# A change to a kernel

A Trainium2 kernel in raw Bass for eight cores. Each change is traced through the code before it is run; then its result is given, and at the end why.

## The inputs

From the reference program:

~~~python
kernel_name = 'mk_macaron_d1_jaxref_1024_02a5f0'
def setup_inputs(seed: int = 0):
    np.random.seed(seed)
    _w = jnp.asarray
    def _L0_attn_setup():
        import jax, jax.numpy as jnp
        import numpy as np
        D_MODEL = 1024
        N_HEADS = 16
        HEAD_DIM = D_MODEL // N_HEADS
        key = jax.random.key(seed)
        ks = jax.random.split(key, 9)
        B, T = (2, 2048)
        s = 1.0 / np.sqrt(D_MODEL)
        x = jax.random.normal(ks[0], (B, T, D_MODEL), dtype=jnp.float32)
        Wq = jax.random.uniform(ks[1], (D_MODEL, D_MODEL), jnp.float32, -s, s)
        bq = jax.random.uniform(ks[2], (D_MODEL,), jnp.float32, -s, s)
        Wk = jax.random.uniform(ks[3], (D_MODEL, D_MODEL), jnp.float32, -s, s)
        bk = jax.random.uniform(ks[4], (D_MODEL,), jnp.float32, -s, s)
        Wv = jax.random.uniform(ks[5], (D_MODEL, D_MODEL), jnp.float32, -s, s)
        bv = jax.random.uniform(ks[6], (D_MODEL,), jnp.float32, -s, s)
        Wp = jax.random.uniform(ks[7], (D_MODEL, D_MODEL), jnp.float32, -s, s)
        bp = jax.random.uniform(ks[8], (D_MODEL,), jnp.float32, -s, s)
        return {'x': x, 'Wq': Wq, 'bq': bq, 'Wk': Wk, 'bk': bk, 'Wv': Wv, 'bv': bv, 'Wp': Wp, 'bp': bp}
    _L0_attn_in = _L0_attn_setup()
    def _L0_ffn_setup():
        import jax, jax.numpy as jnp
        import numpy as np
        E = 8
        K = 2
        D = 1024
        B, N = (4, 4096)
        DC = 512
        key = jax.random.key(seed)
        ks = jax.random.split(key, 6)
        x = jax.random.normal(ks[0], (B, N, D), jnp.float32)
        cond = jax.random.normal(ks[1], (B, N, DC), jnp.float32)
        mask = jnp.ones((B, N), jnp.float32)
        W_shared = jax.random.normal(ks[2], (D, D), jnp.float32) * 0.02
        W_expert = jax.random.normal(ks[3], (D, D), jnp.float32) * 0.02
        W_gate = jax.random.normal(ks[4], (D, E - 1), jnp.float32) * 0.02
        bias = jnp.zeros((D,), jnp.float32)
        return dict(x=x, cond=cond, mask=mask, W_shared=W_shared, W_expert=W_expert, W_gate=W_gate, bias=bias)
    _L0_ffn_in = _L0_ffn_setup()
    _d = {
        "L0_attn_x": _L0_attn_in["x"],
        "L0_attn_Wq": _L0_attn_in["Wq"],
        "L0_attn_bq": _L0_attn_in["bq"],
        "L0_attn_Wk": _L0_attn_in["Wk"],
        "L0_attn_bk": _L0_attn_in["bk"],
        "L0_attn_Wv": _L0_attn_in["Wv"],
        "L0_attn_bv": _L0_attn_in["bv"],
        "L0_attn_Wp": _L0_attn_in["Wp"],
        "L0_attn_bp": _L0_attn_in["bp"],
        "L0_ffn_cond": _L0_ffn_in["cond"],
        "L0_ffn_mask": _L0_ffn_in["mask"],
        "L0_ffn_W_shared": _L0_ffn_in["W_shared"],
        "L0_ffn_W_expert": _L0_ffn_in["W_expert"],
        "L0_ffn_W_gate": _L0_ffn_in["W_gate"],
        "L0_ffn_bias": _L0_ffn_in["bias"],
    }
    _x0 = _d["L0_attn_x"]
    _d["L0_attn_x"] = jax.random.normal(jax.random.fold_in(jax.random.key(seed), 1), (16, 2048, 1024), dtype=_x0.dtype)
    del _x0
    return _d
~~~

## The kernel

This version passes the check below. Parts that the changes do not touch are left out, as marked.

~~~python
import contextlib
import numpy as np
import concourse.bass as bass
import concourse.mybir as mybir
from concourse.bass_utils import run_bass_kernel_spmd
F32 = mybir.dt.float32
BF16 = mybir.dt.bfloat16
AF = mybir.ActivationFunctionType
ALU = mybir.AluOpType
AX = mybir.AxisListType
D = 1024
SEQ = 2048
NSEQ = 2
NCHUNK = 8
NTILE = 32
DCN = 8
HPN = 8
EPS = 1e-5
SCALE = 0.125
BOUND = -0.55 * SCALE
# ... lines 21 to 26 left out
QUADS = [(i // 4, i % 4, hp, j, i * HPN + hp) for i in range(NCHUNK) for hp in range(HPN)
         for j in range(0, 4 * (i % 4) + 4, 2)]
NQUAD = len(QUADS)
NUNIT = NCHUNK * HPN
START = [0] * (NUNIT + 1)
DIAG = [0] * (NQUAD + 1)
# ... lines 33 to 39 stand in the diff
    _size = 512 + 1024 * (_u // HPN % 4 + 1)
    _best = None
    for _pos in [RING - _size, 0] + [e for _, e in LOC[-4:]]:
        if _pos + _size <= RING:
            _v = max([-1, _u - 4] + PRED[-1:] + [v for v in range(_u) if LOC[v][0] < _pos + _size and _pos < LOC[v][1]])
# ... lines 45 to 47 left out
    PRED.append(_best[0])
def is_end(k):
    return 0 <= k < NQUAD and k + 1 == START[QUADS[k][4] + 1]
def is_diag(k):
    return 0 <= k < NQUAD and DIAG[k + 1] > DIAG[k]
def k_off(c, j):
    return max(0, j - 4 * c) * 128
WSLOT = [j % 14 for j in range(32)] + [4, 5, 6, 7, 8, 9, 0, 1] + [7, 8, 9, 8, 9, 9, 14, 15]
WUSE = [sum(WSLOT[i] == WSLOT[j] for i in range(j)) for j in range(48)]
# ... lines 57 to 70 left out
def a_order():
    o = [("ld", n) for n in range(4)] + [("bl", 0)] + [("wl", j) for j in range(8)]
    o += [("ld", n) for n in range(4, 8)] + [("wl", j) for j in range(8, 14)]
    cast = list(range(16, 40))
# ... lines 75 to 199 left out
def c_order():
    o = []
    for i in range(NCHUNK):
        fs = ffn_order(1, i - 1) if i else []
        if i < 7:
# ... lines 205 to 208 left out
            if i == 1:
                first = [[("r", 2, 0)]] + [[("a", 2, n), ("xf", 2, n), ("t", 2, n)] for n in range(4)]
                first += [[], [("ga", 1, 0)], [("gb", 1, 0)]]
            else:
                first = [[], [("ga", 1, i - 1)], [("gb", 1, i - 1)]] if i else []
# ... lines 214 to 228 left out
        else:
            o += [("ga", 1, 6), ("gb", 1, 6)]
            half = fs.index(("f", 1, 25, 0))
# ... lines 232 to 245 left out
            o += [("t", 2, 31), ("ga", 1, 7)]
            o += [("gb", 1, 7)] + ffn_order(1, 7)
    return o
HEAVY = ("q", "k", "v", "f", "p")
DIRECT = NUNIT - 2
def loaded_by(i):
    return min(HPN * i + HPN, DIRECT) - 1
def step_cols(k):
# ... lines 254 to 355 stand in the diff
            u = stores.pop(0)[0]
            out.append(("os", u))
            stored.add(u)
# ... lines 359 to 369 stand in the diff
SHARED = {}
EARLY = [0] * 8
_uses = [0] * 8
# ... lines 373 to 391 stand in the diff
for _e in ORDER:
    if _e[0] == "a":
        XNUSE[_e] = len(XNUSE)
XNENTRY = {v: k for k, v in XNUSE.items()}
TDMA = {}
for _e in ORDER:
    if by_dma(_e):
        _m = XNUSE[("a",) + _e[1:]] % NXN
        TDMA[_e] = (_m, 1 + sum(v[0] == _m for v in TDMA.values()))
RCOUNT = {}
_n = [0, 0, 0]
for _e in ORDER:
    if _e[0] in ("r", "rt"):
        _n[_e[1]] += 1
        for _t in range(4) if _e[0] == "r" else [_e[2]]:
            RCOUNT[_e[1], 4 * _e[2] + _t if _e[0] == "r" else _t] = _n[_e[1]]
def x_home(n):
    return (n, 0) if n < 8 else ((n - 8) % NXA, (n - 8) // NXA + 1)
def qk_n(i, hp, is_k):
    return 16 * i + 8 * is_k + hp
def build_program():
# ... lines 413 to 428 left out
    qd = nc.dram_tensor("qd", [NSEQ, HPN, 128, SEQ], BF16, kind="Internal").ap()
# ... lines 430 to 432 left out
    with contextlib.ExitStack() as st:
        def sb(name, shape, dt):
            return st.enter_context(nc.sbuf_tensor(name, shape, dt))
        def sem(name):
            return st.enter_context(nc.semaphore(name))
        WF = sb("WF", [128, DCN, D], BF16)
        WP = sb("WP", [128, DCN, D], BF16)
        WQKV = sb("WQKV", [128, 3, DCN, D], BF16)
        WGT = sb("WGT", [128, DCN, 7], BF16)
        WGS = sb("WGS", [128, DCN, 7], F32)
        BQ = sb("BQ", [128, DCN], F32)
        BK = sb("BK", [128, DCN], F32)
# ... lines 445 to 450 left out
        SEL = sb("SEL", [128, 2, 128], BF16)
# ... lines 452 to 455 left out
        DSB = sb("DSB", [128, 2, 512], BF16)
# ... lines 457 to 461 left out
        XT2 = sb("XT2", [128, 2, DCN, 512], BF16)
# ... lines 463 to 468 left out
        RS = sb("RS", [128, 3, 2, 4], F32)
# ... lines 470 to 483 left out
        MB = sb("MB", [128, NCHUNK, 4, 2], F32)
        PS = st.enter_context(nc.psum_tensor("PS", [128, 8, 512], F32))
        S_BANK, O_BANK, D_BANK = 0, 4, 5
# ... lines 487 to 504 left out
        def xt(l, i):
            if l == 0 and i != 1:
                return XT1[:, :, :]
            return XT2[:, i % 2, :, :]
# ... lines 509 to 513 left out
        def otc(i):
            return XT1[:, :, :] if i % 2 == 0 else WQKV[:, 0, :, 0:512]
# ... lines 516 to 521 left out
        def ptile(k):
            if k % 3 < 2:
                return PT[:, k % 3, :, :]
            return ATT[:, RING:RING + 2048].rearrange("p (a f) -> p a f", a=4)
# ... lines 526 to 530 left out
        def sbank(e):
            return PS[:, SHARED[e][0], :]
# ... lines 533 to 539 left out
        d_x1 = [sem("d_x1%d" % i) for i in range(8)]
# ... lines 541 to 546 left out
        d_os = [sem("d_os%d" % i) for i in range(2)]
        d_ol = [sem("d_ol%d" % i) for i in range(2)]
        p_sh = [sem("p_sh%d" % i) for i in range(8)]
# ... lines 550 to 555 stand in the diff
        v_s = [sem("v_stats%d" % l) for l in range(3)]
        v_a = [sem("v_apply%d" % l) for l in range(3)]
        v_mk = sem("v_mask")
# ... lines 559 to 562 left out
        a_wc = sem("a_wcast")
        a_br = sem("a_brow")
        a_r = [sem("a_rstd%d" % l) for l in range(3)]
# ... lines 566 to 571 stand in the diff
        g_wc = sem("g_wcast")
        def filled(e, entry):
            b, m = SHARED[entry]
            e.wait_ge(p_sh[b], m + 1)
        def read_out(e, entry):
            b, m = SHARED[entry]
            e.wait_ge(r_sh[b], m + 1)
        def transposed(e, entry):
            if entry in TDMA:
                b, m = TDMA[entry]
                e.wait_ge(d_t[b], 16 * m)
            else:
                read_out(e, entry)
        def was_filled(instr, entry):
            instr.then_inc(p_sh[SHARED[entry][0]], 1)
        def was_read(instr, entry):
            instr.then_inc(r_sh[SHARED[entry][0]], 1)
# ... lines 589 to 600 left out
        def summed(e, j):
            e.wait_ge(v_ws, j + 1 - 2 * (j > 5) - (j - 3) * (3 < j < 6))
            if j > 3:
                e.wait_ge(g_ws, min(2, j - 3))
# ... lines 605 to 612 left out
        def cast(e, j):
            m = sum(p <= j for p in ON_POOL)
            if j - 15 - m:
                e.wait_ge(a_wc, j - 15 - m)
            if m:
                e.wait_ge(g_wc, m)
        def cast_piece(e, j, copy):
            w, dc = divmod(j - 16, 8)
# ... lines 621 to 625 left out
        def normalised_tile(e, entry):
# ... lines 627 to 629 left out
            if n and (entry in ON_ACT) != (("a", l, n - 1) in ON_ACT):
                e.wait_ge(v_a[l], n)
# ... lines 632 to 638 left out
        def store_qk(e, en):
            i, hp = en[1], en[2]
# ... lines 641 to 645 left out
        def store_v(e, en):
# ... lines 647 to 649 left out
            e.dma_start(out=vd[m // 16, :, :, m % 16, :].rearrange("h p f -> p h f"),
                        in_=VST[:, m % NVT, :].rearrange("p (h f) -> p h f", h=HPN)).then_inc(d_v[m % NVT], 16)
        def gpsimd_program(e):
# ... lines 653 to 680 left out
            for en in ORDER:
                if en[0] == "xf":
# ... lines 683 to 685 left out
                    e.wait_ge(v_a[l], m + 1)
# ... lines 687 to 709 left out
                elif en[0] == "bc":
# ... lines 711 to 721 left out
                    m.then_inc(g_ot, 1)
        G_CONST = 16
        def sync_program(e):
            for en in ORDER:
                if en[0] == "wl" and en[1] < 48:
# ... lines 727 to 730 left out
                    else:
                        dc = j % 8
# ... lines 733 to 735 left out
                    if j >= 46:
                        e.wait_ge(d_x1[j - 46], 16 * (x_home(j - 20)[1] + 1))
                        e.wait_ge(v_a[1], j - 19)
# ... lines 739 to 743 left out
                elif en[0] == "ld":
                    m = en[1]
                    b, use = x_home(m)
                    if use:
                        e.wait_ge(d_x1[b], 16 * use)
                        e.wait_ge(v_a[1], (m - 8 if use == 1 else m - NXA) + 1)
                    e.dma_start(out=xtile(0, m), in_=x_in[m * 128:(m + 1) * 128, :]).then_inc(d_xa[b], 16)
                elif en[0] == "sx":
# ... lines 752 to 754 left out
                    if l == 0:
                        e.dma_start(out=x1d[m], in_=xtile(0, m)).then_inc(d_x1[x_home(m)[0]], 16)
# ... lines 757 to 763 left out
                elif en[0] == "al":
                    u = en[1]
                    i, hp = divmod(u, HPN)
                    s, c = divmod(i, 4)
                    if hp == 0:
                        last = qk_n(i, HPN - 1, 1)
                        for b in range(NQK):
                            e.wait_ge(d_qk[b], 16 * ((last - b) // NQK + 1))
# ... lines 772 to 775 left out
                    if PRED[u] >= 0:
                        e.wait_ge(p_pv, START[PRED[u] + 1])
                    w = (c + 1) * 512
                    e.dma_start(out=qtile(u), in_=qd[s, hp, :, c * 512:w]).then_inc(d_al[u % 4], 16)
                    e.dma_start(out=ktile(u), in_=kd[s, hp, :, 0:w]).then_inc(d_al[u % 4], 16)
                    e.dma_start(out=vtile(u).rearrange("p (j f) -> p j f", f=128),
                                in_=vd[s, hp, :, 0:4 * c + 4, :]).then_inc(d_al[u % 4], 16)
                elif en[0] == "t" and en in TDMA:
                    l, n = en[1], en[2]
                    x = old_tile_free(e, en)
                    e.wait_ge(v_a[l], n + 1)
                    e.dma_start_transpose(out=x, in_=XN[:, XNUSE[("a", l, n)] % NXN, :]).then_inc(
                        d_t[TDMA[en][0]], 16)
                elif en[0] == "os" and en[1] < DIRECT:
                    u = en[1]
                    e.wait_ge(g_ot, u + 1)
                    e.dma_start(out=od[u // HPN, u % HPN], in_=OTT[:, u % 2, :]).then_inc(d_os[u % 2], 16)
                elif en[0] == "ol":
# ... lines 794 to 802 left out
                    e.dma_start(out=otc(i)[:, 0:hps, :],
                                in_=od[i, 0:hps].rearrange("h p f -> p h f")).then_inc(d_ol[i % 2], 16)
                elif en[0] == "xl":
                    m = en[1]
                    b, use = x_home(m)
                    e.wait_ge(d_x1[b], 16 * (use + 1))
                    if m < 2:
                        cast(e, 46 + m)
                    if m < NXA:
                        e.wait_ge(d_x1[m], 16 * 5)
                        e.wait_ge(v_a[1], NTILE)
                    elif m < NXC:
                        filled(e, ("v", NTILE - 1, 1))
# ... lines 816 to 818 left out
            for b in range(NXC):
                e.wait_ge(d_o[b], 16 * ((NTILE - 1 - b) // NXC + 1))
        def tensor_program(e):
            e.wait_ge(g_c, G_CONST)
            after = set()
            def bank_free(en):
                b, m = SHARED[en]
                if m:
                    e.wait_ge(r_sh[b], m)
                if en in ATTENDED and b < S_BANK + 4 and b not in after:
                    e.wait_ge(a_ex, 2 * NQUAD)
                elif en in ATTENDED and b in (O_BANK, D_BANK) and b not in after:
# ... lines 831 to 854 stand in the diff
                vv = vtile(u)
                e.wait_ge(a_ex, 2 * k + 2)
                if is_diag(k):
                    e.wait_ge(v_mk, DIAG[k + 1])
                if j == 0:
                    if u:
                        e.wait_ge(v_oe, u)
                    else:
                        e.wait_ge(r_sh[O_BANK], EARLY[O_BANK])
                for m in range(2):
                    off = k_off(c, j + m)
                    v = (j + m) * 128
                    for g in range(4):
                        e.matmul(PS[32 * g:32 * g + 32, O_BANK, off:512],
                                 vv[:, v + 32 * g:v + 32 * g + 32], ptile(k)[:, 2 * m + g // 2, off:512],
                                 start=(j + m == 0), stop=(j + m == end))
                for m in range(2):
                    off = k_off(c, j + m)
                    for h in range(2):
                        g = 2 * h + (m if c else 0)
                        i = e.matmul(PS[32 * g:32 * g + 32, D_BANK, off:512], ONES[:, 0:32],
                                     ptile(k)[:, 2 * m + h, off:512],
                                     start=(j == 0 and (m == 0 or c > 0)),
# ... lines 878 to 938 stand in the diff
                    r = XNUSE[("a", l, n)] % NXN
                    bank_free(en)
                    e.wait_ge(v_a[l], n + 1)
                    pv = sbank(en).bitcast(BF16)
                    for dc in range(DCN):
                        i = e.transpose(pv[:, dc * 128:(dc + 1) * 128],
                                        XN[:, r, dc * 128:(dc + 1) * 128], IDE[:, :])
                    was_filled(i, en)
                elif kind == "bb":
                    r, h = en[1], en[2]
                    bank_free(en)
                    e.wait_ge(a_br, r + 1)
                    was_filled(e.matmul(sbank(en), ONES[0:1, :], CASTS[r][:, h * 512:(h + 1) * 512],
                                        start=True, stop=True), en)
                elif kind == "ga":
                    l, i = en[1], en[2]
                    x = xt(2 * l, i)
                    bank_free(en)
                    if l == 0 and i == 0:
                        e.wait_ge(v_c, 2)
                    for t in range(4):
                        transposed(e, ("t", 2 * l, 4 * i + t))
                        for dc in range(DCN):
                            m = e.matmul(sbank(en)[:, t * 8:t * 8 + 7], x[:, dc, t * 128:(t + 1) * 128],
                                         WGT[:, dc, :], start=(dc == 0),
                                         stop=(dc == DCN - 1))
                    was_filled(m, en)
                elif kind == "n":
                    w, i = en[1], en[2]
                    bank_free(en)
                    e.wait_ge(g_sq, 16 * i + 8 * w + 8)
                    for hp in range(HPN):
                        a, b = hp % 4, hp // 4
                        m = e.matmul(sbank(en)[32 * a:32 * a + 32, :], BD[:, b, :], SQ[:, hp, :],
                                     start=(b == 0), stop=(b == 1))
                    was_filled(m, en)
                elif kind == "b2":
                    s = en[1]
                    bank_free(en)
                    e.wait_ge(v_dg, s + 1)
# ... lines 979 to 988 stand in the diff
                nonlocal nch
                instr.then_inc(v_ch, 1)
                nch += 1
                e.wait_ge(v_ch, nch)
            def half_stats(l, n, h):
                i, t = divmod(n, 4)
                b = n % 8
                m = e.bn_stats(BNS[:, b, 6 * h:6 * h + 6], xtile(l, n)[:, h * 512:(h + 1) * 512])
                if h:
                    step(m)
                    e.bn_aggr(MV[:, l, i % 2, t, :], BNS[:, b, :]).then_inc(v_s[l], 1)
            e.memset(PS[:, D_BANK, :], 0.0).then_inc(v_c, 1)
            for en in ORDER:
                kind = en[0]
                if kind == "st":
                    n = en[1]
                    e.wait_ge(d_xa[x_home(n)[0]], 16 * (x_home(n)[1] + 1))
                    half_stats(0, n, 0)
                    half_stats(0, n, 1)
                elif kind == "bc0":
                    e.wait_ge(d_g, 16)
                    e.tensor_copy(WGT[:, :, :], WGS[:, :, :]).then_inc(v_c, 1)
# ... lines 1011 to 1016 stand in the diff
                    filled(e, en)
                    x = old_tile_free(e, en)
                    was_read(e.tensor_copy(x, sbank(en).bitcast(BF16).rearrange("p (c f) -> p c f", c=DCN)), en)
                elif kind == "a" and en not in ON_ACT:
                    l, n = en[1], en[2]
                    i, t = divmod(n, 4)
                    xn = normalised_tile(e, en)
                    e.tensor_scalar(xn, xtile(l, n), MV[:, l, i % 2, t, 0:1],
                                    RS[:, l, i % 2, t:t + 1], ALU.subtract, ALU.mult).then_inc(v_a[l], 1)
                elif kind == "ga":
                    l, i = en[1], en[2]
                    filled(e, en)
                    g = sbank(en)[:, 0:32].rearrange("p (t g) -> p t g", g=8)[:, :, 0:7]
                    step(e.tensor_reduce(GM[:, :], g, axis=AX.X, op=ALU.max))
                    i = e.tensor_tensor(GD[:, :, 0:7], g, GM[:, :].unsqueeze(2).broadcast_to([128, 4, 7]),
                                        ALU.subtract)
                    was_read(i, en)
                elif kind == "gb":
# ... lines 1035 to 1037 left out
                    step(m)
                    step(e.tensor_tensor(GT[:, :], G8[:, :, 0:1].rearrange("p t o -> p (t o)"),
                                         G8[:, :, 1:2].rearrange("p t o -> p (t o)"), ALU.add))
                    step(e.reciprocal(GR[:, :], GT[:, :]))
                    step(e.scalar_tensor_tensor(GW[:, :, :], G8[:, :, 0:2], 0.5,
                                                GR[:, :].unsqueeze(2).broadcast_to([128, 4, 2]),
                                                ALU.mult, ALU.mult))
                    step(e.tensor_reduce(GG[:, en[2] % 2, :], GW[:, :, :], axis=AX.X, op=ALU.add))
                elif kind == "f":
                    l, n, h = en[1], en[2], en[3]
                    x = xtile(2 * l, n)[:, h * 512:(h + 1) * 512]
                    filled(e, en)
# ... lines 1050 to 1058 stand in the diff
                    if m == 0:
                        e.wait_ge(d_b, 16 * 4)
                    if m >= NQK:
                        e.wait_ge(d_qk[m % NQK], 16 * (m // NQK))
                        e.wait_ge(g_sq, m - NQK + 1)
                    filled(e, en)
                    bias = BQ if kind == "q" else BK
                    was_read(e.tensor_scalar(QKS[:, m % NQK, :], sbank(en), bias[:, hp:hp + 1], None, ALU.add), en)
                elif kind == "v":
# ... lines 1068 to 1070 left out
                    if n == 2 and h == 0:
                        read_out(e, ("bb", 2, 1))
                    if n == 0:
                        read_out(e, ("bb", 1, h))
                    filled(e, en)
                    was_read(e.tensor_tensor(VST[:, n % NVT, h * 512:(h + 1) * 512], sbank(en),
                                             BV[:, h * 512:(h + 1) * 512], ALU.add), en)
# ... lines 1078 to 1081 left out
                elif kind == "b1":
                    i = en[1]
                    read_out(e, ("n", 1, i))
                    step(e.tensor_reduce(NM[:, :], NQN[:, 1, i // 4 * 4:i + 1], axis=AX.X, op=ALU.max))
                    step(e.tensor_scalar(NV[:, :], NQN[:, 0, i:i + 1], NM[:, 0:1], BOUND, ALU.add, ALU.mult))
                    e.tensor_scalar(DG[:, :], IDE[:, :], NV[:, 0:1], None, ALU.mult).then_inc(v_dg, 1)
                elif kind == "b2":
                    filled(e, en)
                    i = e.tensor_reduce(MB[:, en[1], :, :],
                                        sbank(en)[:, 0:128].rearrange("p (a r) -> p a r", r=32)[:, :, 0:4].rearrange(
                                            "p a (b h) -> p a b h", h=2), axis=AX.X, op=ALU.min)
                    was_read(i, en)
                elif kind == "mk":
                    k = en[1]
                    c, j = QUADS[k][1], QUADS[k][3]
                    e.wait_ge(a_ex, 2 * k + 2)
                    p = diagonal(ptile(k), k_off(c, j))
                    tri = TRI[:, :].unsqueeze(1).unsqueeze(1).broadcast_to([128, 2, 2, 128])
                    e.tensor_tensor(p, p, tri, ALU.mult).then_inc(v_mk, 1)
                elif kind == "oe":
                    u = en[1]
# ... lines 1103 to 1109 stand in the diff
                    n, h = en[1], en[2]
                    x = xtile(2, n)[:, h * 512:(h + 1) * 512]
# ... lines 1112 to 1119 stand in the diff
                kind = en[0]
                if kind == "bl":
                    e.dma_start(out=ROWS[0], in_=b_f).then_inc(d_f, 16)
                    e.dma_start(out=WGS[:, :, :], in_=wg).then_inc(d_g, 16)
# ... lines 1124 to 1127 left out
                elif kind == "br":
# ... lines 1129 to 1132 left out
                    else:
                        e.wait_ge(d_f, 16)
                        e.activation(CASTS[0], ROWS[0], AF.Copy, scale=0.5).then_inc(a_br, 1)
                elif kind == "bb":
                    r, h = en[1], en[2]
                    filled(e, en)
# ... lines 1139 to 1143 left out
                elif en in ON_ACT:
# ... lines 1145 to 1147 left out
                    e.activation(xn, xtile(l, n), AF.Identity, bias=NMR[:, t:t + 1],
                                 scale=RS[:, l, i % 2, t:t + 1]).then_inc(v_a[l], 1)
# ... lines 1150 to 1155 left out
                elif kind == "r":
                    l, i = en[1], en[2]
                    e.wait_ge(v_s[l], 4 * i + 4)
                    e.activation(LV[:, l, :], MV[:, l, i % 2, :, 1:2].rearrange("p t o -> p (t o)"),
                                 AF.Ln, bias=EPSC).then_inc(a_ch, 1)
                    nch += 1
                    e.wait_ge(a_ch, nch)
                    e.activation(RS[:, l, i % 2, :], LV[:, l, :], AF.Exp, scale=-0.5).then_inc(a_r[l], 1)
                elif kind == "rt":
                    l, n = en[1], en[2]
                    i, t = divmod(n, 4)
                    e.wait_ge(v_s[l], n + 1)
                    e.activation(LV[:, l, t:t + 1], MV[:, l, i % 2, t, 1:2],
                                 AF.Ln, bias=EPSC).then_inc(a_ch, 1)
                    nch += 1
                    norm = ("a", l, n) in ON_ACT
                    if norm:
                        e.activation(NGM[:, t:t + 1], MV[:, l, i % 2, t, 0:1], AF.Copy, scale=-1.0).then_inc(a_ch, 1)
                        nch += 1
                    e.wait_ge(a_ch, nch)
                    e.activation(RS[:, l, i % 2, t:t + 1], LV[:, l, t:t + 1], AF.Exp, scale=-0.5).then_inc(a_r[l], 1)
                    if norm:
                        e.wait_ge(a_r[l], RCOUNT[l, n])
                        e.activation(NMR[:, t:t + 1], NGM[:, t:t + 1], AF.Copy,
                                     scale=RS[:, l, i % 2, t:t + 1]).then_inc(a_ch, 1)
                        nch += 1
                        e.wait_ge(a_ch, nch)
# ... lines 1183 to 1213 stand in the diff
            block.tensor(tensor_program)
            block.vector(vector_program)
            block.scalar(scalar_program)
            block.sync(sync_program)
# ... lines 1218 to 1252 left out
~~~

## The check

Each version is built for the chip and then run in the instruction-level simulator with its race detector on. The run must end, and the outputs must be finite and agree with the reference within bounds. A version can fail by a data race, a semaphore race, a deadlock, NaN or inf, wrong values, a read of memory that it has not written, or a refusal by the build. The simulator fills memory that was never written with NaN and refuses most reads of bytes that still belong to an earlier tile. The race detector takes semaphore waits and drains, with what follows from them, as order. Queue order serves between TensorE's matmuls and transposes, except in the row-tile case below; on another engine it does not order a compute instruction's write after an earlier compute instruction's read, whatever the distance. It also counts as data races, when nothing orders them, two engines on one PSUM bank and 32-partition quadrant, reads included; two matmuls from different row tiles of one tiling mode into one bank and quadrant; and two Pool instructions in which different Q7 cores both read or both write the same 16 partitions, the cores being counted from each operand's start partition. A wait on an engine's compute instruction covers its earlier compute instructions. Most reads of SBUF or PSUM bytes last written under another tensor's name are refused, padding included.

## Change 1, to the kernel above

~~~diff
--- before.py
+++ after.py
@@ -33,7 +33,7 @@
 for _k, _q in enumerate(QUADS):
     START[_q[4] + 1] = _k + 1
     DIAG[_k + 1] = DIAG[_k] + (_q[3] >= 4 * _q[1])
-LAG = 2
+NPT = 3
 RING = 10240
 LOC, PRED = [], []
 for _u in range(NUNIT):
@@ -254,102 +254,58 @@
     c, j = QUADS[k][1], QUADS[k][3]
     return [512 - k_off(c, j + m) for m in range(2)]
 def valued(k):
-    if k >= NQUAD:
-        return [k - LAG]
-    m = k - START[QUADS[k][4]]
-    if m < 2:
-        return [k - LAG] if k >= LAG else []
-    return [] if m % 2 else [k - LAG, k - LAG + 1]
+    return [k - 2, k - 1] if k >= 2 else []
 def scalar_work(k):
     w = sum(250 + 1.68 * n for n in step_cols(k)) if k < NQUAD else 0
-    return w + 1230 * is_end(k - LAG - 1)
+    return w + 1230 * is_end(k)
 def tensor_work(k):
-    n = 0.42 * sum(step_cols(k)) if k < NQUAD else 0
-    v = valued(k)
-    return 240 + n + 120 * bool(v) + 0.62 * sum(sum(step_cols(q)) for q in v)
+    return 190 + 1.05 * sum(step_cols(k)) if k < NQUAD else 0
 MATMUL = 213
 NDC = 8
+def follow(e):
+    if e[0] == "f" and e[1] == 0 and e[2] >= 8:
+        return [("hs", 1, e[2], e[3])]
+    if e[0] == "p":
+        return [("hs", 2, e[1], e[2])]
+    return []
+def feeds(light, e):
+    if light[0] == "ol":
+        return e[0] == "p" and e[1] // 4 == light[1]
+    if light[0] != "t":
+        return False
+    if e[0] == "f":
+        return light[1] == 2 * e[1] and light[2] == e[2]
+    return e[0] in ("q", "k", "v") and light[1] == 1 and light[2] // 4 == (e[1] // 4 if e[0] == "v" else e[1])
 def make_order():
     other = a_order() + c_order()
+    heavy = [e[0] in HEAVY for e in other]
+    first = other.index(("v", 3, 1))
+    last = len(other)
+    left = LEFT
+    while left:
+        last -= 1
+        left -= heavy[last]
+    total = sum(heavy[first + 1:last])
+    ready = [sum(heavy[first + 1:other.index(("v", 4 * i + 3, 1)) + 1]) + 6 for i in range(NCHUNK)]
     out = []
-    k = avail = before = loaded = 0
+    pos = k = avail = before = loaded = ended = p = hold = wait = pend = 0
+    credit = 0.0
     stored = set()
+    ends, stores = [], []
+    split = None
     def loads():
         nonlocal loaded
-        while loaded < NUNIT and START[loaded + 1] <= avail and START[PRED[loaded] + 1] <= max(0, k - LAG):
+        while loaded < NUNIT and START[loaded + 1] <= avail and PRED[loaded] < ended:
             out.append(("al", loaded))
             loaded += 1
-    heavy = [e[0] in HEAVY for e in other]
-    first = other.index(("v", 3, 1))
-    end = len(other) - 1
-    left = 26
-    while left:
-        left -= heavy[end]
-        end -= 1
-    total = sum(heavy[first + 1:end + 1])
-    ready = [sum(heavy[first + 1:other.index(("v", 4 * i + 3, 1)) + 1]) + 6 for i in range(NCHUNK)]
-    elapsed = need = 0
-    ends, stores = [], []
-    p = hold = wait = pend = 0
-    def step():
-        nonlocal k, elapsed, need
-        out.append(("qd", k))
-        v = k - LAG
-        if is_end(v):
-            out.append(("oe", QUADS[v][4]))
-            ends.append(QUADS[v][4])
-        if is_diag(k - 1):
-            out.append(("mk", k - 1))
-        elapsed = tensor_work(k) + min(max(0, elapsed - need), 500)
-        need = 2500
-        if k < NQUAD:
-            slow = 0
-            for i in range(QUADS[k][4] // HPN, NCHUNK):
-                until = ready[i + 1] if i + 1 < NCHUNK else total
-                todo = range(k, START[HPN * (i + 1)])
-                ahead = max(1, until - p) * NDC * MATMUL + sum(tensor_work(q) for q in todo)
-                slow = max(slow, ahead / sum(scalar_work(q) for q in todo))
-            need = scalar_work(k) * slow
-        k += 1
-        loads()
-    def spread():
-        u = ends.pop(0)
-        out.append(("bc", u))
-        stores.append([u, 2])
-    for n, e in enumerate(other):
-        if e[0] == "ol":
-            while loaded_by(e[1]) not in stored:
-                if ends:
-                    spread()
-                elif stores:
-                    u = stores.pop(0)[0]
-                    out.append(("os", u))
-                    stored.add(u)
-                else:
-                    step()
-        if e[0] == "pt" or not heavy[n]:
-            out.append(e)
-            continue
-        if n > first:
-            p += 1
-            hold -= 1
-            wait -= 1
-            if wait == 0:
-                avail = pend
-                loads()
-            for m in range(NDC):
-                free = NQUAD <= k < NQUAD + LAG or k < avail and (hold < 0 or k < before)
-                if ends:
-                    if not m and elapsed >= 2400 and (not free or elapsed + 4 * MATMUL >= need):
-                        spread()
-                        if free:
-                            step()
-                elif free and elapsed >= need and m not in (1, NDC - 1):
-                    if m:
-                        out.append(("pt", e, m))
-                    step()
-                elapsed += MATMUL
-        out.append(e)
+    def counted(e):
+        nonlocal p, hold, wait, avail, pend, before
+        p += 1
+        hold -= 1
+        wait -= 1
+        if wait == 0:
+            avail = pend
+            loads()
         for s in stores:
             s[1] -= 1
         while stores and stores[0][1] <= 0:
@@ -359,11 +315,121 @@
         if e[0] == "v" and e[1] % 4 == 3 and e[2] == 1:
             pend, wait = START[HPN * (e[1] // 4) + HPN], 2 if e[1] > 3 else 5
             hold, before = wait + 4, START[HPN * (e[1] // 4)]
-    while ends or stores:
-        if ends:
-            spread()
-        out.append(("os", stores.pop(0)[0]))
+    def single():
+        nonlocal pos
+        e = other[pos]
+        pos += 1
+        out.append(e)
+        out.extend(follow(e))
+        if pos > first:
+            counted(e)
+    def pair():
+        n = pos + 1
+        while n < last and not heavy[n]:
+            n += 1
+        if n >= last or any(feeds(t, other[n]) for t in other[pos + 1:n]):
+            return None
+        return other[pos], other[pos + 1:n], other[n]
+    def free():
+        return k == NQUAD or k < avail and (hold < 0 or k < before)
+    def spread():
+        while ends:
+            u = ends.pop(0)
+            out.append(("bc", u))
+            stores.append([u, 4])
+    def cycle(half):
+        nonlocal k, pos, split, ended
+        if is_diag(k - 2):
+            out.append(("mk", k - 2))
+        out.extend([("sc", k - 1, 0), ("sc", k - 1, 1)])
+        now = split
+        if not now:
+            now = pair()
+            out.append(("half", now[0], now[2], 0, NDC))
+        if k < NQUAD:
+            out.append(("sc", k, 0))
+        if is_diag(k - 1):
+            out.append(("mk", k - 1))
+        if split or not half:
+            out.append(("half", now[0], now[2], 1, NDC // 2))
+        if k < NQUAD:
+            out.append(("sc", k, 1))
+        if split or not half:
+            out.append(("half", now[0], now[2], 1, NDC))
+        spread()
+        out.append(("vl", k))
+        if split or not half:
+            x, between, y = now
+            pos += 2 + len(between)
+            if y[0] == "f" and any(t[0] == "gb" for t in between):
+                out.extend([x] + between + [y] + follow(x) + follow(y))
+            else:
+                out.extend([x, y] + follow(x) + follow(y) + between)
+        if is_end(k - 1):
+            out.append(("oe", ended))
+            ends.append(ended)
+            ended += 1
+        loads()
+        if split or not half:
+            counted(x)
+            counted(y)
+            split = None
+        else:
+            split = now
+        k += 2
+    def pace():
+        slow = 0
+        for i in range(QUADS[min(k, NQUAD - 1)][4] // HPN, NCHUNK):
+            until = ready[i + 1] if i + 1 < NCHUNK else total
+            todo = range(k - 1, START[HPN * (i + 1)])
+            ahead = max(1, until - p) * NDC * MATMUL + sum(tensor_work(q) for q in todo)
+            slow = max(slow, ahead / max(1, sum(scalar_work(q) for q in todo)))
+        return slow * (scalar_work(k - 1) + scalar_work(k)) - tensor_work(k - 1) - tensor_work(k)
+    while pos < len(other):
+        e = other[pos]
+        if not heavy[pos]:
+            if e[0] == "ol":
+                while loaded_by(e[1]) not in stored:
+                    if ends:
+                        spread()
+                    u = stores.pop(0)[0]
+                    out.append(("os", u))
+                    stored.add(u)
+            out.append(e)
+            pos += 1
+            continue
+        if pos <= first or pos >= last or k > NQUAD:
+            single()
+            if pos >= last and ends:
+                spread()
+            continue
+        if k == 0 and free():
+            out.extend([("sc", 0, 0), ("sc", 0, 1)])
+            k = 2
+            single()
+            continue
+        if not free():
+            single()
+            continue
+        if split:
+            cycle(True)
+            credit = 0.0
+            continue
+        due = pace() + credit
+        if not pair() or due > 2.5 * NDC * MATMUL:
+            credit -= NDC * MATMUL
+            single()
+        elif due < 1.5 * NDC * MATMUL and k < NQUAD:
+            cycle(True)
+            credit = 0.0
+        else:
+            cycle(False)
+            credit = max(-0.0, due - 2 * NDC * MATMUL)
+    assert k > NQUAD and not ends
+    for u, _ in stores:
+        out.append(("os", u))
     return out
+LEFT = 22
 ORDER = make_order()
 def by_dma(e):
     return e[0] == "t" and (e[1], e[2] // 4) not in ((0, 0), (0, 1), (1, 0), (2, NCHUNK - 1))
@@ -373,19 +439,30 @@
 _banks = (6, 7, 0, 1, 2, 3, 4)
 _turn = 0
 for _e in ORDER:
-    if _e[0] == "pt":
-        _e = _e[1]
-    if _e == ("qd", 0):
+    if _e == ("sc", 0, 0):
         EARLY = list(_uses)
         _banks = (6, 7)
     elif _e == ("oe", NUNIT - 1):
-        _banks = (6, 7, 0, 1, 2, 3, 4, 5)
-    if _e[0] in ("bb", "t", "ga", "f", "q", "k", "v", "n", "b2", "bc", "p") and not by_dma(_e) and _e not in SHARED:
-        _b = _banks[_turn % len(_banks)]
-        _turn += 1
-        SHARED[_e] = (_b, _uses[_b])
-        _uses[_b] += 1
+        _banks = (6, 7, 1, 2, 3, 4, 5)
+    for _h in _e[1:3] if _e[0] == "half" else [_e]:
+        if _h[0] == "pt":
+            _h = _h[1]
+        if _h[0] in ("bb", "t", "ga", "f", "q", "k", "v", "n", "b2", "p") and not by_dma(_h) and _h not in SHARED:
+            _b = _banks[_turn % len(_banks)]
+            _turn += 1
+            SHARED[_h] = (_b, _uses[_b])
+            _uses[_b] += 1
 ATTENDED = {_e for _e in ORDER[ORDER.index(("oe", NUNIT - 1)):] if _e in SHARED}
+SPREAD_AT = {}
+SPREAD_BY = [0] * (NQUAD + 1)
+_n = _k = 0
+for _e in ORDER:
+    if _e[0] == "bc":
+        SPREAD_AT[_e[1]] = _k
+        _n += 1
+    elif _e[0] == "sc" and _e[2] == 0:
+        _k = _e[1]
+        SPREAD_BY[_k] = _n
 ON_DVE = {("t", 0, 4), ("t", 0, 5)} | {("t", 1, _n) for _n in range(4)}
 ON_ACT = {("a", 0, _n) for _n in range(4, 8)} | {("a", 1, _n) for _n in range(3)}
 XNUSE = {}
@@ -550,6 +627,7 @@
         r_sh = [sem("r_sh%d" % i) for i in range(8)]
         p_qk = sem("p_scores")
         p_pv = sem("p_values")
+        p_bc = sem("p_spread")
         v_ch = sem("v_chain")
         v_ws = sem("v_wsum")
         g_ws = sem("g_wsum")
@@ -566,6 +644,7 @@
         a_ge = sem("a_gate")
         a_ex = sem("a_exp")
         a_rc = sem("a_recip")
+        a_ln = sem("a_logsum")
         g_b = [sem("g_bias0"), sem("g_biasp"), sem("g_bias2")]
         g_sq = sem("g_square")
         g_ot = sem("g_ot")
@@ -831,24 +910,25 @@
                     e.wait_ge(v_oe, NUNIT)
                 if en in ATTENDED:
                     after.add(b)
-            def scores(k):
+            def scores(k, m):
                 s, c, hp, j, u = QUADS[k]
                 q, kk = qtile(u), ktile(u)
-                if k == START[u]:
+                if k == START[u] and m == 0:
                     e.wait_ge(d_al[u % 4], 48 * (u // 4 + 1))
-                for m in range(2):
-                    off = k_off(c, j + m)
-                    if k:
-                        e.wait_ge(a_ex, 2 * (k - 1) + m + 1)
-                    else:
-                        for h in range(2):
-                            e.wait_ge(r_sh[S_BANK + 2 * m + h], EARLY[S_BANK + 2 * m + h])
+                off = k_off(c, j + m)
+                if k:
+                    e.wait_ge(a_ex, 2 * (k - 1) + m + 1)
+                    if m == 0 and SPREAD_BY[k] > SPREAD_BY[k - 1]:
+                        e.wait_ge(a_ln, SPREAD_BY[k])
+                else:
                     for h in range(2):
-                        i = e.matmul(PS[:, S_BANK + 2 * m + h, off:512],
-                                     kk[64 * h:64 * h + 64, (j + m) * 128:(j + m + 1) * 128],
-                                     q[64 * h:64 * h + 64, off:512],
-                                     start=True, stop=True)
-                    i.then_inc(p_qk, 1)
+                        e.wait_ge(r_sh[S_BANK + 2 * m + h], EARLY[S_BANK + 2 * m + h])
+                for h in range(2):
+                    i = e.matmul(PS[:, S_BANK + 2 * m + h, off:512],
+                                 kk[64 * h:64 * h + 64, (j + m) * 128:(j + m + 1) * 128],
+                                 q[64 * h:64 * h + 64, off:512],
+                                 start=True, stop=True)
+                i.then_inc(p_qk, 1)
             def values(k):
                 s, c, hp, j, u = QUADS[k]
                 end = 4 * c + 3
@@ -878,61 +958,77 @@
                                      stop=(j + m >= end - (1 if c else 0)))
                 i.then_inc(p_pv, 1)
             done = {}
+            def begin(en):
+                bank_free(en)
+                if en[0] in ("q", "k"):
+                    if en[2] == 0:
+                        for t in range(4):
+                            transposed(e, ("t", 1, 4 * en[1] + t))
+                        if en[1] == 0:
+                            cast(e, 31 if en[0] == "k" else 23)
+                elif en[0] == "v" and en[1:] == (0, 0):
+                    cast(e, 39)
+                elif en[0] == "p":
+                    i, t = divmod(en[1], 4)
+                    if t == 0 and en[2] == 0:
+                        e.wait_ge(d_ol[i % 2], 16 * (i // 2 + 1))
+                    if en[1:] == (0, 0):
+                        cast(e, 47)
+            def operands(en, dc):
+                if en[0] in ("q", "k"):
+                    i, hp = en[1], en[2]
+                    return WQKV[:, int(en[0] == "k"), dc, hp * 128:(hp + 1) * 128], XT2[:, i % 2, dc, :]
+                n, h = en[-2], en[-1]
+                i, t = divmod(n, 4)
+                if en[0] == "f":
+                    return xt(2 * en[1], i)[:, dc, t * 128:(t + 1) * 128], WF[:, dc, h * 512:(h + 1) * 512]
+                if en[0] == "v":
+                    return XT2[:, i % 2, dc, t * 128:(t + 1) * 128], WQKV[:, 2, dc, h * 512:(h + 1) * 512]
+                return otc(i)[:, dc, t * 128:(t + 1) * 128], WP[:, dc, h * 512:(h + 1) * 512]
             def product(en, upto):
-                kind = en[0]
-                begin = done.get(en, 0)
+                start = done.get(en, 0)
                 done[en] = upto
-                if not begin:
-                    bank_free(en)
-                if kind in ("q", "k"):
-                    i, hp = en[1], en[2]
-                    w = int(kind == "k")
-                    if not begin and hp == 0:
-                        for t in range(4):
-                            transposed(e, ("t", 1, 4 * i + t))
-                        if i == 0:
-                            cast(e, 31 if w else 23)
-                else:
-                    n, h = en[-2], en[-1]
-                    i, t = divmod(n, 4)
-                if kind == "v" and n == 0 and h == 0 and not begin:
-                    cast(e, 39)
-                if kind == "p" and not begin:
-                    if t == 0 and h == 0:
-                        e.wait_ge(d_ol[i % 2], 16 * (i // 2 + 1))
-                    if n == 0 and h == 0:
-                        cast(e, 47)
-                for dc in range(begin, upto):
-                    if kind == "f":
-                        if en[1] == 0 and n == 0 and dc % 2 == 0:
-                            summed(e, 4 * h + dc // 2)
-                        a = xt(2 * en[1], i)[:, dc, t * 128:(t + 1) * 128]
-                        b = WF[:, dc, h * 512:(h + 1) * 512]
-                    elif kind == "v":
-                        a = XT2[:, i % 2, dc, t * 128:(t + 1) * 128]
-                        b = WQKV[:, 2, dc, h * 512:(h + 1) * 512]
-                    elif kind == "p":
-                        if n == NTILE - 4 and h == 0 and dc >= DIRECT % HPN:
-                            e.wait_ge(g_ot, NUNIT + dc - HPN + 1)
-                        a = otc(i)[:, dc, t * 128:(t + 1) * 128]
-                        b = WP[:, dc, h * 512:(h + 1) * 512]
-                    else:
-                        a = WQKV[:, w, dc, hp * 128:(hp + 1) * 128]
-                        b = XT2[:, i % 2, dc, :]
+                if not start:
+                    begin(en)
+                for dc in range(start, upto):
+                    if en[0:3] == ("f", 0, 0) and dc % 2 == 0:
+                        summed(e, 4 * en[3] + dc // 2)
+                    if en == ("p", NTILE - 4, 0) and dc >= DIRECT % HPN:
+                        e.wait_ge(g_ot, NUNIT + dc - HPN + 1)
+                    a, b = operands(en, dc)
                     m = e.matmul(sbank(en), a, b, start=(dc == 0), stop=(dc == DCN - 1))
                 if upto == DCN:
                     was_filled(m, en)
+            def halves(x, y, phase, upto):
+                start = done.get((x, phase), 0)
+                done[x, phase] = upto
+                done[x] = done[y] = DCN
+                if not phase and not start:
+                    begin(x)
+                    begin(y)
+                upper, lower = (x, y) if not phase else (y, x)
+                for dc in range(start, upto):
+                    a, b = operands(upper, dc)
+                    m = e.matmul(sbank(upper), a[0:64], b[0:64], start=(phase == 0 and dc == 0),
+                                 stop=(phase == 1 and dc == DCN - 1))
+                    a, b = operands(lower, dc)
+                    n = e.matmul(sbank(lower), a[64:128], b[64:128], start=(phase == 0 and dc == 0),
+                                 stop=(phase == 1 and dc == DCN - 1))
+                if phase and upto == DCN:
+                    was_filled(m, y)
+                    was_filled(n, x)
             for en in ORDER:
                 kind = en[0]
-                if kind == "qd":
-                    k = en[1]
-                    if k < NQUAD:
-                        scores(k)
-                    for v in valued(k):
+                if kind == "sc":
+                    scores(en[1], en[2])
+                elif kind == "vl":
+                    for v in valued(en[1]):
                         values(v)
+                elif kind == "half":
+                    halves(*en[1:])
                 elif kind == "pt":
                     product(en[1], en[2])
-                elif kind in HEAVY:
+                elif kind in HEAVY and done.get(en) != DCN:
                     product(en, DCN)
                 elif kind == "t" and en not in TDMA:
                     l, n = en[1], en[2]
@@ -979,10 +1075,15 @@
                     was_filled(e.matmul(sbank(en)[:, 0:128], ONES[:, :], DG[:, :], start=True, stop=True), en)
                 elif kind == "bc":
                     u = en[1]
-                    bank_free(en)
+                    e.wait_ge(a_ex, 2 * SPREAD_AT[u] + 1)
+                    if u:
+                        e.wait_ge(a_ln, u)
                     e.wait_ge(v_ds, u + 1)
-                    was_filled(e.matmul(sbank(en), SEL[:, 0 if u // HPN % 4 else 1, :], DSB[:, u % 2, :],
-                                        start=True, stop=True), en)
+                    for g in range(4):
+                        i = e.matmul(PS[32 * g:32 * g + 32, S_BANK, :],
+                                     SEL[:, 0 if u // HPN % 4 else 1, 32 * g:32 * g + 32], DSB[:, u % 2, :],
+                                     start=True, stop=True)
+                    i.then_inc(p_bc, 1)
         def vector_program(e):
             nch = 0
             def step(instr):
@@ -1011,6 +1112,10 @@
                 elif kind == "s1":
                     read_out(e, ("f", 0) + en[1:])
                     half_stats(1, en[1], en[2])
+                elif kind == "hs":
+                    l, n, h = en[1:]
+                    read_out(e, ("f", 0, n, h) if l == 1 else ("p", n, h))
+                    half_stats(l, n, h)
                 elif kind == "ws" and en[1] not in (4, 5):
                     sum_pieces(e, en[1]).then_inc(v_ws, 1)
                 elif kind == "t" and en in ON_DVE:
@@ -1050,9 +1155,6 @@
                     e.wait_ge(g_b[2 * l], n + 1)
                     i = e.scalar_tensor_tensor(x, sbank(en), GG[:, n // 4 % 2, n % 4:n % 4 + 1], x, ALU.mult, ALU.add)
                     was_read(i, en)
-                    if l == 0 and n >= 8:
-                        read_out(e, en)
-                        half_stats(1, n, h)
                 elif kind in ("q", "k"):
                     i, hp = en[1], en[2]
                     m = qk_n(i, hp, kind == "k")
@@ -1103,7 +1205,7 @@
                     e.wait_ge(p_pv, START[u + 1])
                     if u >= 2:
                         e.wait_ge(g_ot, u - 1)
-                        filled(e, ("bc", u - 2))
+                        e.wait_ge(p_bc, u - 1)
                     e.tensor_copy(DSB[:, u % 2, :], PS[:, D_BANK, :]).then_inc(v_ds, 1)
                     e.tensor_copy(OS[:, u % 2, :], PS[:, O_BANK, :]).then_inc(v_oe, 1)
                 elif kind == "p":
@@ -1112,8 +1214,6 @@
                     filled(e, en)
                     e.wait_ge(g_b[1], n + 1)
                     was_read(e.tensor_tensor(x, x, sbank(en), ALU.add), en)
-                    read_out(e, en)
-                    half_stats(2, n, h)
         def scalar_program(e):
             nch = 0
             for en in ORDER:
@@ -1183,31 +1283,30 @@
                 elif kind == "ga":
                     read_out(e, en)
                     e.activation(GE[:, :, 0:7], GD[:, :, 0:7], AF.Exp).then_inc(a_ge, 1)
-                elif kind == "qd" and en[1] < NQUAD:
-                    k = en[1]
+                elif kind == "sc":
+                    k, m = en[1:]
                     s, c, hp, j, u = QUADS[k]
-                    if k == START[u // HPN * HPN]:
+                    if k == START[u // HPN * HPN] and m == 0:
                         read_out(e, ("b2", u // HPN))
-                    for m in range(2):
-                        off = k_off(c, j + m)
-                        e.wait_ge(p_qk, 2 * k + m + 1)
-                        if k == 0:
-                            e.wait_ge(v_a[1], 8)
-                            e.wait_ge(d_x1[6], 16)
-                            e.wait_ge(d_x1[7], 16)
-                        if k > LAG:
-                            e.wait_ge(p_pv, k - LAG)
-                        e.activation(ptile(k)[:, 2 * m:2 * m + 2, off:512],
-                                     PS[:, S_BANK + 2 * m:S_BANK + 2 * m + 2, off:512], AF.Exp,
-                                     bias=MB[:, u // HPN, hp % 4, hp // 4:hp // 4 + 1], scale=SCALE).then_inc(a_ex, 1)
+                    off = k_off(c, j + m)
+                    e.wait_ge(p_qk, 2 * k + m + 1)
+                    if k == 0 and m == 0:
+                        e.wait_ge(v_a[1], 8)
+                        e.wait_ge(d_x1[6], 16)
+                        e.wait_ge(d_x1[7], 16)
+                    if k >= NPT:
+                        e.wait_ge(p_pv, k - NPT + 1)
+                    e.activation(ptile(k)[:, 2 * m:2 * m + 2, off:512],
+                                 PS[:, S_BANK + 2 * m:S_BANK + 2 * m + 2, off:512], AF.Exp,
+                                 bias=MB[:, u // HPN, hp % 4, hp // 4:hp // 4 + 1], scale=SCALE).then_inc(a_ex, 1)
                 elif kind == "bc":
                     u = en[1]
-                    filled(e, en)
+                    e.wait_ge(p_bc, u + 1)
                     if u >= 2:
                         e.wait_ge(g_ot, u - 1)
                     rr = RR[:, u % 2, :]
-                    was_read(e.activation(rr, sbank(en), AF.Ln), en)
-                    read_out(e, en)
+                    e.activation(rr, PS[:, S_BANK, :], AF.Ln).then_inc(a_ln, 1)
+                    e.wait_ge(a_ln, u + 1)
                     e.activation(rr, rr, AF.Exp, scale=-1.0).then_inc(a_rc, 1)
         EPSC = EPS
         with nc.Block() as block:
~~~

### Trace

1. Hunks in order.
   - `LAG` becomes `NPT = 3`.
   - The ORDER builder now emits `sc k m`, `half`, `vl`, `hs`, `bc` and `oe` in cycles of two quads. Before, it emitted `qd` and `pt`.
   - Bank allocation: `bc` leaves SHARED, the tail banks lose bank 0, and `SPREAD_AT`/`SPREAD_BY` are added.
   - Semaphores `p_bc` and `a_ln` are new.
   - `scores(k, m)` is split by m and gains an `a_ln` wait.
   - `begin`/`operands`/`product` are refactored. `halves` is new: 64-row matmuls into the shared banks of x and y.
   - `bc` moves to `S_BANK` as four 32-column matmuls.
   - Vector: `hs` replaces the inline half statistics, and `oe` waits on `p_bc`.
   - Scalar: exp is split by m and waits on `NPT`; `bc` reads `S_BANK`.

2. Quad counts. One sequence and head pair has 2+4+6+8 = 20 quads, so NQUAD = 20·8·2 = 320. k starts at 2 after `sc 0 0`, `sc 0 1`, then steps by 2 to 320. The cycle at k emits `sc(k-1)`, `sc(k)` and `vl(k)` = values(k-2), values(k-1). At k=2 that is values 0 and 1; at k=320 it is 318 and 319, and no `sc` 320. Every quad is valued once, after its exps are issued.

3. P tile ring. Does exp(k) overwrite a tile that values still reads? `if k >= NPT: e.wait_ge(p_pv, k - NPT + 1)`. For k=10 the wait is 8, meaning values 0..7 done, and slot 10%3 = 7%3. In cycle 10, values up to 7 came from vl(8), issued earlier. No cycle and no overwrite.

4. Sums spread in `S_BANK`. Does `bc` collide with exp reads of bank 0? It is emitted after `sc(k,1)`, so SPREAD_AT = k, and it waits for `a_ex` 2k+1, which is the exp of (k,0), the reader of banks 0 and 1. The next writer of bank 0, sc(k+1,0), waits `a_ln` up to SPREAD_BY[k+1], set by the Ln that reads `PS[:, S_BANK, :]`. Consecutive spreads wait `a_ln` u. `DSB` slot reuse waits `p_bc` u-1, that is, spread u-2 is done. This closes. The four column tiles use all 128 rows, so no row tile is crossed here.

5. Tail banks. `_banks = (6, 7, 1, 2, 3, 4, 5)` keeps late products off bank 0, where remaining spreads go. Banks 1 to 3 wait `a_ex` 640, banks 4 and 5 `v_oe`. The printed part closes.

6. Statistics. `hs` waits `read_out` of its own f or p entry and comes after x and y on the vector queue. The second half runs `step(m)` before `bn_aggr`, and that wait covers the first half's earlier `bn_stats`. This closes.

7. `halves` operands. `a[0:64]`, `b[0:64]` and `a[64:128]`, `b[64:128]` start at partitions 0 and 64, as `scores` already slices. Output is 128 partitions by 512 columns in one bank. Legal. Start flags: only phase 0, dc=0 starts, once per bank; phase 1 accumulates; stop falls at phase 1, dc=7. All 16 half products reach each of x and y. Arithmetic is right.

8. `halves` banks. Take x in bank 6 and y in bank 7. Phase 0 sets `upper, lower = (x, y)`: row tile 0 writes bank 6, row tile 64 writes bank 7. Within the phase the tiles keep to different banks. Phase 1 sets `(y, x)`: row tile 0 now writes bank 7, row tile 64 writes bank 6. So bank 7, all four quadrants, is written by row tile 64 at (phase 0, dc 7) and by row tile 0 at (phase 1, dc 0); bank 6 likewise, reversed. Same tiling mode (64 rows, 128 columns). The Trainium skill's PSUM page says different row tiles may not access one bank at the same time and that software must synchronise them. The check does not accept TensorE queue order across row tiles of one tiling mode in one bank and quadrant. Does some wait order the phases?

9. Unsplit cycle, k = K. TensorE order is sc(K-1,0), sc(K-1,1), half 0, sc(K,0), half 1 to dc 4, sc(K,1), half 1 to dc 8. `bank_free` runs only under `if not phase and not start`, so phase 1 has no wait of its own. The one printed between is sc(K,0): `e.wait_ge(a_ex, 2 * (k - 1) + m + 1)` = 2K-1. That count is met by exp(K-1,0), which waited `p_qk` 2K-1, raised by sc(K-1,0). That lies before half 0 on TensorE, so it says nothing about half 0's end. The `a_ln` wait covers spreads emitted in earlier cycles, and any `d_al` wait covers loads whose `p_pv` waits concern earlier values. No path runs from half 0's last matmuls to half 1's first. With K = 320 there is no `sc` between at all.

10. Split cycle, for contrast. exp(K,0) waited for sc(K,0), which follows half 0, and a wait on an engine's compute instruction covers its earlier compute instructions. So the phases are ordered there. The suspicion stands only for `cycle(False)`.

11. Is `cycle(False)` reached? It needs `due` from 1.5 to 2.5 products with a pair available, or k = NQUAD without a split. Products: f 64+64, q and k 128, v 64, p 64 = 384. Taking off the 22 at the end and the few tens before `first` leaves roughly 320, for 160 cycles of two quads: about two per cycle. `pace` scales `due` to spread the products over the quads, and a larger `due` is lowered by one product per `single()`, bringing it into the window. Many unsplit cycles are therefore expected, though left-out order lines prevent an exact first index.

12. Completion side. `was_filled(m, y)` and `was_filled(n, x)` sit on the last matmuls, so the vector reader waits for both halves; no fault there.

13. One further ordering point. When y is an `f` and `between` holds `gb`, the vector queue gets x, between, y while TensorE issues both halves first. One shared entry in `between` reuses x's bank and is fine; a second would need y's bank before y is read. The lines deciding what lies there are left out, so no finding is taken.

14. Weighing. Rings, spread bank, flags and statistics close. The phase swap in `halves` puts two row tiles onto one bank and quadrant with no semaphore between in every unsplit cycle. It does not depend on timing under a detector that takes only waits and drains, with what follows from them, as order across row tiles of one tiling mode in one bank and quadrant. The values themselves would sum correctly if the order held, so the forecast is a PSUM data race between matmuls.

Verdict before the run: it fails with a data race (chance of passing: 14 in 100).

### Result

The version failed with a data race.

~~~text
PsumBankConflict: PSUM bank conflict (core 0): PE WRITE(PS) and the earlier PE WRITE(PS) both use PSUM bank 7, partitions 0-31, and nothing orders them: the earlier instruction is PE instruction #631 and engine PE is only synchronized with PE instructions through #613. PSUM collision: two Tensor Engine matmuls from different row tiles (stationary operands at SBUF partitions 64 and 0, tiling mode 64x128) write the same PSUM bank quadrant (partitions 0-127 and 0-127) without ordering. The PE array runs different row tiles of one tiling mode concurrently; on trn2 this is NRT error 1004 (PSUM_COLLISION) at 4 or more fp32 columns per matmul and silently wrong sums at 1-2 columns.
Prior Instruction I-820 :  PE Matmult out=[dt.float32@PS_set+3584:[[4096, 128], [1, 512]]] in=[dt.bfloat16@XT2_set+531968:[[8192, 64], [1, 512]], dt.bfloat16@WQKV_set+1588864:[[24576, 64], [1, 128]]] start_tensor_calc=False stop_tensor_calc=False tile_size=(64, 128) tile_position=(64, 0) 
Current Instruction I-825 :  PE Matmult out=[dt.float32@PS_set+3584:[[4096, 128], [1, 512]]] in=[dt.bfloat16@XT2_set+4096:[[8192, 64], [1, 512]], dt.bfloat16@WQKV_set+8832:[[24576, 64], [1, 128]]] start_tensor_calc=False stop_tensor_calc=False tile_size=(64, 128) tile_position=(0, 0) 
~~~

## Trying a fix

Steps 8 and 9 found it. PE #631 (I-820) is the `lower` matmul at dc 7 of phase 0, I-825 the `upper` one at dc 0 of phase 1; both serve ("k", 1, 5) in bank 7. The `a_ex` wait reaches only #613, the end of `sc(K-1,0)`.

~~~diff
--- before.py
+++ after.py
@@ -629,4 +629,5 @@
         p_pv = sem("p_values")
         p_bc = sem("p_spread")
+        p_hf = sem("p_halves")
         v_ch = sem("v_chain")
         v_ws = sem("v_wsum")
@@ -959,4 +960,5 @@
                 i.then_inc(p_pv, 1)
             done = {}
+            begun = []
             def begin(en):
                 bank_free(en)
@@ -1005,6 +1007,9 @@
                 done[x] = done[y] = DCN
                 if not phase and not start:
+                    begun.append(x)
                     begin(x)
                     begin(y)
+                if phase and not start:
+                    e.wait_ge(p_hf, len(begun))
                 upper, lower = (x, y) if not phase else (y, x)
                 for dc in range(start, upto):
@@ -1015,4 +1020,6 @@
                     n = e.matmul(sbank(lower), a[64:128], b[64:128], start=(phase == 0 and dc == 0),
                                  stop=(phase == 1 and dc == DCN - 1))
+                if not phase and upto == DCN:
+                    n.then_inc(p_hf, 1)
                 if phase and upto == DCN:
                     was_filled(m, y)
~~~

The last matmul of phase 0 raises `p_hf` once per pair, and the first call of phase 1 waits for as many counts as pairs have begun, so both banks are ordered before their row tiles swap. The raising matmul is already issued, so the wait cannot deadlock by itself, and each later increment follows the earlier wait. One semaphore is added. The remaining risk is a second fault in the new order that this race hid, such as the `between` case of step 13. Chance of passing: 77 in 100.

The patched version passed the check.

The run confirms that phase 0 and phase 1 needed a completion wait and that the order with it deadlocks nowhere in the simulator; it was not run on a chip. This cures the fault. The split of the products stays. In split cycles the wait repeats order that step 10 found. The printed code shows no other place to mend.

## Why change 1 failed

The deciding rule is on the Trainium skill's PSUM page: different row tiles must not write one bank and quadrant at the same time, and software has to order them. TensorE queue order does not serve there.

Before the change, `product` used all 128 rows, and `scores` kept each 64-row half to its own bank, so neither passed a bank between row tiles of one tiling mode.

A chip is exposed too: the page records error 1004 at 4 or more columns, and these matmuls write 512. Whether this particular pair overlaps on silicon, with scores between, is not run.

The trace in hindsight. Steps 8 and 9 decided it. Rechecked and holding: 320 quads, 160 cycles, 384 products, `p_pv` 8 for quad 10, and 16 half products per entry.

Step 11 was an estimate resting partly on left-out order lines; the reported collision shows that an unordered phase pair is reached. Step 13's doubt about a second shared entry in `between` also rested on left-out lines. The patched version keeps that vector order and completes, so it does not deadlock there in the simulator.

To carry over. When two row tiles of one tiling mode write one PSUM bank and quadrant in turn, as here where the halves of a contraction exchange banks, trace from the last write by one tile to the first write by the other, and look for an explicit drain, or for a completion wait whose chain starts at that last write or at a later TensorE matmul.
